# A change to a kernel

A Trainium2 kernel in raw Bass. Each change is traced through the code before it is run; then its result is given, and at the end why.

## The inputs

From the reference program:

~~~python
kernel_name = 'mk_adaln_d1_jaxref_r8_e7e124'
~~~

The reference program's inputs, by name, type and shape:

~~~text
L0_attn_hidden_states: float32 [8, 256, 128]
L0_attn_ln1_g: float32 [128]
L0_attn_ln1_b: float32 [128]
L0_attn_wq: float32 [128, 128]
L0_attn_bq: float32 [128]
L0_attn_wk: float32 [128, 128]
L0_attn_bk: float32 [128]
L0_attn_wv: float32 [128, 128]
L0_attn_bv: float32 [128]
L0_attn_wproj: float32 [128, 128]
L0_attn_bproj: float32 [128]
L0_attn_ln2_g: float32 [128]
L0_attn_ln2_b: float32 [128]
L0_attn_w1: float32 [128, 512]
L0_attn_b1: float32 [512]
L0_attn_w2: float32 [512, 128]
L0_attn_b2: float32 [128]
L0_ffn_Wg: float32 [8, 128, 128]
L0_ffn_Wu: float32 [8, 128, 128]
L0_ffn_Wd: float32 [8, 128, 128]
L0_ffn_Wr: float32 [128, 8]
L0_ffn_temperature: float32 [1]
L0_c: float32 [8, 128]
L0_wmod: float32 [128, 768]
~~~

## The kernel

This version passes the check below. Parts that the changes do not touch are left out, as marked.

~~~python
import struct
from contextlib import ExitStack
import concourse.bass as bass
from concourse import mybir
from concourse.alu_op_type import AluOpType as ALU
F32 = mybir.dt.float32
BF16 = mybir.dt.bfloat16
F32R = mybir.dt.float32r
ACT = mybir.ActivationFunctionType
AX_X = mybir.AxisListType.X
P = 128
B, S, D = 8, 256, 128
TPB = S // P
NT = B * TPB
NH, HD = 16, 8
H2 = NH // 2
WIN = 64
PAD = WIN // 4
LINE = S + 2 * PAD
# ... lines 20 to 23 left out
FF = 4
E = 8
GT = 4
NG = NT // GT
# ... lines 28 to 38 left out
def build(nc, x, wqkvp, w1, w2, wg, wu, wd, wr, temp, c_t, wmod, cols, rows, ident, alpha, vmask,
          earlier, out):
    ctx = ExitStack()
    def sb(name, shape, dt=F32):
        return ctx.enter_context(nc.sbuf_tensor(name, shape, dt))
    def sem(name):
        return ctx.enter_context(nc.semaphore(name))
    ahead_by = {}
    def counts_from(s, n):
        ahead_by[s.name] = n
        return s
    def after(s, n):
        return (max(n, 0) if isinstance(n, int) else n) + ahead_by.get(s.name, 0)
    def apart(eng):
        eng.sem_inc(waits_met, 1)
    def ds(i, n):
        return slice(i, i + n) if isinstance(i, int) else bass.ds(i, n)
    with ctx:
        wa = sb("wa", [P, 4, D])
        w1s = sb("w1s", [P, FF, P])
        w2s = sb("w2s", [P, FF, D])
        wgs = sb("wgs", [P, E, P])
        wus = sb("wus", [P, E, P])
        wds = sb("wds", [P, E, D])
        wrs = sb("wrs", [P, E])
        temps = sb("temps", [P, 1])
        rtemp = sb("rtemp", [P, 1])
        cts = sb("cts", [P, B])
        wms = sb("wms", [P, 6, D])
        col = sb("col", [P, 7 + FF])
        row = sb("row", [P, 2, D])
        idf = sb("idf", [P, P])
        idb = sb("idb", [P, P], BF16)
# ... lines 72 to 77 stand in the diff
        scb = sb("scb", [P, B, P])
        modb = sb("modb", [P, B, 4, D])
        modt = sb("modt", [P, 2, B])
        xs = sb("xs", [P, NT, D])
        res = sb("res", [P, NT, D])
        st = sb("st", [P, GT, 6])
        mv = sb("mv", [P, GT, 2])
        ve = sb("ve", [P, GT])
        rs = sb("rs", [P, GT])
        xh = sb("xh", [P, TPB, D])
        h1 = sb("h1", [P, TPB, D])
        x1h = sb("x1h", [P, TPB, D])
        x1t = [sb(f"x1t{i}", [P, LINE]) for i in range(2)]
        x1v = [sb(f"x1v{i}", [P, LINE]) for i in range(2)]
        qk = sb("qk", [P, 2, LINE])
        qkr = sb("qkr", [P, 2, LINE])
        parts = sb("parts", [P, 3, 2, LINE], BF16)
        nm = sb("nm", [P, 8, H2])
        mp = sb("mp", [P, 2, 4 * H2], BF16)
        mt = sb("mt", [2 * 4 * H2, P], BF16)
        prob = [sb(f"prob{i}", [P, H2, 2, WIN]) for i in range(2)]
        pvs = sb("pvs", [P, 4, P])
        rsum = sb("rsum", [P, NH, 2])
        fac = sb("fac", [P, NH, 2])
        ctxn = sb("ctxn", [P, 2, 2, D])
        ctxt = sb("ctxt", [P, S])
        xh2 = [sb(f"xh2{i}", [P, GT, D]) for i in range(2)]
        h2t = sb("h2t", [P, NT * P])
        gt = sb("gt", [P, FF, GW])
        resb = sb("resb", [P, GT, D])
        comb = sb("comb", [P, GT, D])
        h3t = sb("h3t", [P, NT * P])
        rt = [sb(f"rt{i}", [P, NT, E]) for i in range(5)]
        rc = [sb(f"rc{i}", [P, NT, E, E]) for i in range(2)]
        rsm = [sb(f"rsm{i}", [P, NT]) for i in range(3)]
        sg = [sb(f"sg{i}", [P, GW]) for i in range(2)]
        hh = [sb(f"hh{i}", [P, GW]) for i in range(E)]
        acc = sb("acc", [P, GT, D])
        fin = sb("fin", [P, GT, D])
        with ExitStack() as attention:
            vb = [attention.enter_context(nc.sbuf_tensor(f"vb{i}", [P, 2, NH, 2, 2, VC], F32)) for i in range(2)]
            qst = [[attention.enter_context(nc.sbuf_tensor(f"qst{i}{eo}", [P, H2, S], BF16)) for eo in range(2)]
                   for i in range(2)]
            kst = [attention.enter_context(nc.sbuf_tensor(f"kst{i}", [P, H2, LINE], BF16)) for i in range(2)]
        wpart = sb("wpart", [P, 2, E, P], F32R)
        wrest = sb("wrest", [P, 2, E, P], F32R)
        h3part = sb("h3part", [P, NT * P], F32R)
        h3rest = sb("h3rest", [P, NT * P], F32R)
        bk = [ctx.enter_context(nc.psum_tensor(f"bank{i}", [P, 512], F32)) for i in range(8)]
        psa, psb, (psv, pst), (w0b, w1b) = bk[0:2], bk[2:4], bk[4:6], bk[6:8]
        scr = nc.dram_tensor("stack_scratch", [B, P, TERMS, 2, LINE], BF16, kind="Internal").ap()
        scr_rows = scr.rearrange("b (r h d) t k n -> b r k (d t) h n", r=2, h=H2)
        waits_met = sem("waits_met")
        x_first, x_rest = sem("x_first"), sem("x_rest")
        c_loaded, small_loaded, wa_loaded = sem("c_loaded"), sem("small_loaded"), sem("wa_loaded")
        late_loaded = sem("late_loaded")
# ... lines 134 to 139 stand in the diff
        mod_ready = sem("mod_ready")
        modt_done, modt_ready = sem("modt_done"), sem("modt_ready")
        ln_dve, ln_pool = sem("ln_dve"), sem("ln_pool")
        xt_done = sem("xt_done")
        x1t_ready = sem("x1t_ready")
        x1v_ready = sem("x1v_ready")
        qk_done, qk_ready = sem("qk_done"), sem("qk_ready")
        parts_step = sem("parts_step")
        q_written, k_written = sem("q_written"), sem("k_written")
        stack_ready = sem("stack_ready")
        v_done, v_ready = sem("v_done"), sem("v_ready")
        a_done, max_done = sem("a_done"), sem("max_done")
        mp_step = sem("mp_step")
        mt_done, mt_ready = sem("mt_done"), sem("mt_ready")
        mrow_ready = sem("mrow_ready")
        b_done, exp_done = sem("b_done"), sem("exp_done")
        pv_done = sem("pv_done")
        pvs_ready, pt_done = sem("pvs_ready"), sem("pt_done")
        norm_step = sem("norm_step")
        ctx_done, ctxt_ready = sem("ctx_done"), sem("ctxt_ready")
        proj_done, att_ready = sem("proj_done"), sem("att_ready")
        ln2_step, ln2_root = sem("ln2_step"), sem("ln2_root")
        gate_step = sem("gate_step")
        xh2_ready = sem("xh2_ready")
        t2_done, h2t_ready = sem("t2_done"), sem("h2t_ready")
        w1_done, gelu_done = sem("w1_done"), sem("gelu_done")
        w2_done = sem("w2_done")
        resb_ready = sem("resb_ready")
        comb_step = sem("comb_step")
        ln3_step, ln3_root = sem("ln3_step"), sem("ln3_root")
# ... lines 170 to 180 left out
        ahead = [att_ready, ctxt_ready, proj_done, ctx_done, norm_step, exp_done, pv_done, pvs_ready, pt_done,
                 h2t_ready, t2_done]
        for s in ahead:
            counts_from(s, 1)
        counts_from(out_stored, 16)
        def finish(eng, g):
            eng.wait_ge(acc_step, after(acc_step, GT * E * (g + 1)))
            eng.wait_ge(out_stored, after(out_stored, 16 * g))
            gb = modb[:, ds(2 * g, 2), GB:GB + 1, :].broadcast_to([P, 2, TPB, D])
# ... lines 190 to 194 left out
        def group_normed(norm, prep, ahead):
            return None if norm else 0 if prep else 1 if ahead else 2
# ... lines 197 to 203 left out
            step(B - 1, 1, False, False, False)
        @block.sync
        def _(sp):
            def write_parts(b):
                sp.wait_ge(parts_step, after(parts_step, 3 * (b + 1)))
                apart(sp)
                dst = scr[ds(b, 1)].rearrange("b p t k n -> (b p) t k n")
                for t0, n, k, src in ((0, 3, 0, parts[:, 0:1, 0, :].broadcast_to([P, 3, LINE])),
                                      (3, 2, 0, parts[:, 1:2, 0, :].broadcast_to([P, 2, LINE])),
                                      (5, 1, 0, parts[:, 2:3, 0, :]),
                                      (0, 3, 1, parts[:, :, 1, :]),
                                      (3, 2, 1, parts[:, 0:2, 1, :]),
                                      (5, 1, 1, parts[:, 0:1, 1, :])):
                    sp.dma_start(dst[:, t0:t0 + n, k, :], src).then_inc((q_written, k_written)[k], 16)
            def read_stacks(b, n):
                sp.wait_ge(b_done, after(b_done, 8 * (b - 1)))
                apart(sp)
                for k, stack, written, cols in ((0, qst[n][0], q_written, slice(0, S)),
                                                (1, kst[n], k_written, slice(0, LINE)),
                                                (0, qst[n][1], q_written, slice(LINE - S, LINE))):
                    sp.wait_ge(written, after(written, 48 * (b + 1)))
                    apart(sp)
                    for r in range(2):
                        src = scr_rows[ds(b, 1), r, k, :, :, cols].rearrange("b r h n -> (b r) h n")
                        sp.dma_start(stack[64 * r:64 * r + ROWS], src).then_inc(stack_ready, 16)
            def write_mrow(b, n, hf):
                sp.wait_ge(mt_ready, after(mt_ready, 2 * b + hf + 1))
                apart(sp)
                for par in range(2):
                    for part in range(2):
# ... lines 234 to 240 stand in the diff
            for dst, src in ((col, cols), (row, rows.rearrange("o (r d) -> o r d", r=2).broadcast_to([P, 2, D])),
                             (idf, ident)):
                sp.dma_start(dst[:], src).then_inc(small_loaded, 16)
            sp.dma_start(xs[:, 2:NT], x_v[:, 2:NT]).then_inc(x_rest, 16)
            sp.dma_start(wa[:], wqkvp.rearrange("p (c d) -> p c d", c=4)).then_inc(wa_loaded, 16)
            for dst, src in ((alph, alpha), (vmsk, vmask)):
                sp.dma_start(dst[:], src).then_inc(small_loaded, 16)
            write_parts(0)
            sp.wait_ge(ones_ready, after(ones_ready, 4))
            read_stacks(0, 0)
# ... lines 251 to 263 stand in the diff
                    write_mrow(b + 1, 1 - n, 0)
# ... lines 265 to 270 stand in the diff
                sp.wait_ge(fin_step, after(fin_step, 2 * g + 2))
                apart(sp)
                sp.dma_start(out_v[:, ds(GT * g, GT)], fin[:]).then_inc(out_stored, 16)
# ... lines 274 to 279 stand in the diff
                    pe.wait_ge(mod_ready, after(mod_ready, 2 * (b - 1)))
                pe.matmul(bank[:], scb[:, b, :], wms[:, 0:4, :], start=True, stop=True).then_inc(mod_done, 1)
            def transpose_x(b):
                pe.wait_ge(ln_dve, after(ln_dve, 14 * (b + 1)))
                for k in range(TPB):
                    m = pe.transpose(w0b[:, k * P:(k + 1) * P], x1h[:, k, :], idf[:])
                m.then_inc(xt_done, 1)
            def project_qk(b, n):
                pe.wait_ge(x1t_ready, after(x1t_ready, 2 * (b + 1)))
                pe.matmul(w0b[:, 0:LINE], wa[:, 0, :], x1t[n][:], start=True, stop=True)
                pe.matmul(w1b[:, 0:LINE], wa[:, 1, :], x1t[n][:], start=True, stop=True
                          ).then_inc(qk_done, 1)
            def project_v(b, n, eo):
                pe.wait_ge(x1v_ready, after(x1v_ready, b + 1))
                for sel in range(2):
                    j, at = 2 * eo + sel, 32 * eo + P * sel
                    m = pe.matmul(w0b[:, j * P:(j + 1) * P], x1v[n][:, at:at + P], wa[:, 2, :],
                                  start=True, stop=True)
                m.then_inc(v_done, 1)
            def spans(g):
                eo, par, sel = g // 4, g // 2 % 2, g % 2
                return par, [(half, 32 * (4 * sel + 2 * half + eo)) for half in range(2)]
            def scores_a(b, n, g):
                pe.wait_ge(stack_ready, after(stack_ready, 96 * (b + 1)))
                if g == 0:
                    pe.wait_ge(mt_ready, after(mt_ready, 2 * b))
                else:
                    pe.wait_ge(max_done, after(max_done, 8 * b + g - 1))
                apart(pe)
                par, halves = spans(g)
                eo = g // 4
                rows_ = slice(64 * par, 64 * par + ROWS)
# ... lines 312 to 317 left out
            def scores_b(b, n, g):
# ... lines 319 to 324 left out
                rows_ = slice(64 * par, 64 * par + MROWS)
# ... lines 326 to 336 left out
            def probs_v(b, n, gp):
# ... lines 338 to 342 left out
                for hg in range(2):
                    for sel in range(2):
                        for ct in range(4):
                            h2, at = 4 * hg + ct, S * par + P * hg + WIN * sel
                            m = pe.matmul(psv[32 * ct:32 * ct + 32, at:at + WIN],
# ... lines 348 to 356 left out
            def gather_context(b):
                pe.wait_ge(norm_step, after(norm_step, 6 * (b + 1)))
                for eo in range(2):
                    for half in range(2):
                        at = 32 * eo + WIN * half
                        dst = w1b[:, at:at + 2 * P].rearrange("p (s q) -> p s q", s=2)[:, :, 0:WIN]
                        m = pe.matmul(dst, ctxn[:, eo, half, :], idf[:], start=(eo == half == 0), stop=True,
                                      skip_group_check=True)
                m.then_inc(ctx_done, 1)
            def project_out(b):
                pe.wait_ge(ctxt_ready, after(ctxt_ready, b + 1))
                for k in range(TPB):
                    m = pe.matmul(w1b[:, k * P:(k + 1) * P], ctxt[:, k * P:(k + 1) * P], wa[:, 3, :],
                                  start=True, stop=True)
                m.then_inc(proj_done, 1)
            def turn_tokens(g):
# ... lines 373 to 375 left out
                elif g == 1:
# ... lines 377 to 382 left out
            def first(g, c):
                pe.wait_ge(h2t_ready, after(h2t_ready, g + 1))
                if g:
                    pe.wait_ge(gelu_done, after(gelu_done, FF * (g - 1) + c + 1))
                elif c < 2:
                    pe.wait_ge(exp_done, after(exp_done, 8 * B))
                elif c == 2:
                    pe.wait_ge(norm_step, after(norm_step, 6 * B))
                pe.matmul(bk[2 + c][:], w1s[:, c, :], h2t[:, GW * g:GW * (g + 1)], start=True, stop=True
                          ).then_inc(w1_done, 1)
            for s in ahead:
                pe.sem_inc(s, 1)
            pe.sem_inc(out_stored, 16)
            pe.wait_ge(c_loaded, after(c_loaded, 32))
            modulation(0, bk[0])
            modulation(1, bk[1])
            pe.wait_ge(sc_step, after(sc_step, 3))
            for j in range(2):
                m = pe.matmul(w0b[:, B * j:B * j + B], wms[:, 4 + j, :], sce[:, 3, :], start=True, stop=True)
            m.then_inc(modt_done, 1)
            modulation(2, bk[2])
            pe.wait_ge(small_loaded, after(small_loaded, 80))
            pe.wait_ge(wa_loaded, after(wa_loaded, 16))
            pe.wait_ge(consts, after(consts, 2))
            pe.wait_ge(modt_ready, after(modt_ready, 2))
            transpose_x(0)
            project_qk(0, 0)
            modulation(3, bk[3])
            pe.wait_ge(qk_ready, after(qk_ready, 4))
            transpose_x(1)
            project_qk(1, 1)
            modulation(4, bk[4])
            pe.wait_ge(qk_ready, after(qk_ready, 8))
            project_v(0, 0, 0)
            project_v(0, 0, 1)
            for g in range(5):
                scores_a(0, 0, g)
            transpose_m(0, 0, w1b)
            for g in range(5, 8):
                scores_a(0, 0, g)
            pe.wait_ge(v_ready, after(v_ready, 4))
            project_v(1, 1, 0)
            project_v(1, 1, 1)
            modulation(5, bk[5])
            modulation(6, bk[4])
            pe.wait_ge(mt_ready, after(mt_ready, 1))
            modulation(7, w1b)
            scores_b(0, 0, 0)
            scores_b(0, 0, 1)
            pe.wait_ge(mod_ready, after(mod_ready, 2 * B))
            def step(b, n, norm, prep, ahead):
                def a(g):
                    if ahead:
                        scores_a(b + 1, 1 - n, g)
                scores_b(b, n, 2)
                pe.wait_ge(max_done, after(max_done, 8 * (b + 1)))
                transpose_m(b, 1, psa[0])
# ... lines 440 to 445 stand in the diff
                    transpose_x(b + 2)
                a(2)
                if not ahead:
                    turn_tokens(0)
                probs_v(b, n, 1)
                if prep:
                    pe.wait_ge(att_ready, after(att_ready, b))
                    project_qk(b + 2, n)
                a(3)
# ... lines 455 to 460 stand in the diff
                        pe.wait_ge(qk_ready, after(qk_ready, 4 * (b + 3)))
                    else:
                        pe.wait_ge(v_ready, after(v_ready, 4 * (b + 2)))
                        pe.wait_ge(att_ready, after(att_ready, b))
                    transpose_m(b + 1, 0, w1b)
                else:
# ... lines 467 to 474 stand in the diff
                probs_v(b, n, 3)
                if ahead:
                    scores_b(b + 1, 1 - n, 0)
                else:
                    pe.wait_ge(late_loaded, after(late_loaded, 128))
                    first(0, 0)
                if prep:
                    project_v(b + 2, n, 0)
                    project_v(b + 2, n, 1)
                if ahead:
                    pe.wait_ge(mt_ready, after(mt_ready, 2 * b + 3))
                else:
                    first(0, 1)
# ... lines 488 to 493 stand in the diff
                else:
                    first(0, 2)
                project_out(b)
            steps(pe, step)
            def second(g, c):
                if c == 0 and g:
                    pe.wait_ge(comb_step, after(comb_step, 3 * g - 2))
                pe.wait_ge(gelu_done, after(gelu_done, FF * g + c + 1))
                for k in range(GT):
                    m = pe.matmul(bk[6][:, k * P:(k + 1) * P], gt[:, c, k * P:(k + 1) * P], w2s[:, c, :],
                                  start=(c == 0 and k == 0), stop=(c == FF - 1), skip_group_check=True)
                m.then_inc(w2_done, 1)
            def turn_normed(g, bank):
                pe.wait_ge(ln3_step, after(ln3_step, 13 * (g + 1)))
                if g < 2:
                    pe.wait_ge(h2t_ready, after(h2t_ready, NG))
                for k in range(GT):
                    m = pe.transpose(bank[:, k * P:(k + 1) * P], xh2[g % 2][:, k, :], idf[:])
                m.then_inc(t3_done, 1)
            def router(g):
                pe.wait_ge(h3t_ready, after(h3t_ready, 4 * (g + 1)))
                for k in range(GT):
                    t = GT * g + k
                    m = pe.matmul(bk[7][:, E * t:E * t + E], h3t[:, t * P:(t + 1) * P], wrs[:], start=True, stop=True)
                m.then_inc(router_done, 1)
            def by_parts(bank, w, g, e):
                tokens, tokens_rest = h3part[:, ds(GW * g, GW)], h3rest[:, ds(GW * g, GW)]
                pe.matmul(bank[:], wpart[:, w, e, :], tokens_rest, start=True, stop=False)
                pe.matmul(bank[:], wrest[:, w, e, :], tokens, start=False, stop=False)
                return pe.matmul(bank[:], wpart[:, w, e, :], tokens, start=False, stop=True)
            def gate_up(g, e):
# ... lines 525 to 528 left out
                by_parts(bk[e % 2], 0, g, e).then_inc(gate_done, 1)
                pe.wait_ge(hh_ready, after(hh_ready, u - 1))
                by_parts(bk[2 + e % 2], 1, g, e).then_inc(up_done, 1)
            def down(u, e):
                pe.wait_ge(hh_ready, after(hh_ready, u + 1))
                pe.wait_ge(acc_step, after(acc_step, GT * (u - 1)))
                for k in range(GT):
                    m = pe.matmul(bk[4 + e % 2][:, k * P:(k + 1) * P], hh[e][:, k * P:(k + 1) * P], wds[:, e, :],
# ... lines 537 to 539 left out
            for g in range(NG):
                for c in range(FF):
# ... lines 542 to 548 left out
                elif g < NG - 1:
# ... lines 550 to 553 left out
            for u in range(E * NG):
# ... lines 555 to 557 left out
                if u == 1:
                    turn_normed(NG - 2, bk[4])
                elif u == 3:
                    router(NG - 2)
                elif u == E + 3:
                    turn_normed(NG - 1, bk[6])
                elif u == E + 5:
                    router(NG - 1)
        @block.scalar
        def _(act):
            def copy_mod(b, bank):
                act.wait_ge(mod_done, after(mod_done, b + 1))
                act.activation(modb[:, ds(b, 1), CA, :], bank[:, 0:D], ACT.Identity, bias=1.0).then_inc(mod_ready, 1)
                act.activation(modb[:, ds(b, 1), SA:, :], bank[:, D:4 * D], ACT.Copy).then_inc(mod_ready, 1)
            def copy_xt(b, n):
                act.wait_ge(xt_done, after(xt_done, b + 1))
                act.wait_ge(qk_done, after(qk_done, b - 1))
                act.activation(x1t[n][:, PAD:PAD + S], w0b[:, 0:S], ACT.Identity, bias=col[:, LN1B:LN1B + 1],
                               scale=col[:, LN1G:LN1G + 1]).then_inc(x1t_ready, 1)
                ends = w0b[:, 0:2 * (S - PAD)].rearrange("p (a c) -> p a c", a=2)[:, :, 0:PAD]
# ... lines 578 to 580 left out
                act.activation(pads[:, 1, LINE // 2 - PAD:], ends[:, 1, :], ACT.Identity,
                               bias=col[:, LN1B:LN1B + 1], scale=col[:, LN1G:LN1G + 1]).then_inc(x1t_ready, 1)
            def copy_qk(b):
# ... lines 584 to 587 left out
                act.activation(qk[:, 0, :], w0b[:, 0:LINE], ACT.Identity, bias=bqs[:], scale=SCALE
                               ).then_inc(qk_ready, 1)
                act.activation(parts[:, 0, 0, :], w0b[:, 0:LINE], ACT.Identity, bias=bqs[:], scale=SCALE
                               ).then_inc(qk_ready, 1)
                act.activation(qk[:, 1, :], w1b[:, 0:LINE], ACT.Identity, bias=col[:, BK:BK + 1]
                               ).then_inc(qk_ready, 1)
                act.activation(parts[:, 0, 1, :], w1b[:, 0:LINE], ACT.Identity, bias=col[:, BK:BK + 1]
                               ).then_inc(qk_ready, 1)
            def copy_v(b, n):
                act.wait_ge(v_done, after(v_done, 2 * (b + 1)))
                act.wait_ge(pv_done, after(pv_done, 4 * (b - 1)))
                for eo in range(2):
                    for half in range(2):
                        p = slice(WIN * half, WIN * half + WIN)
                        src = w0b[p, 2 * P * eo:2 * P * (eo + 1)].rearrange("p (s h d) -> p s h d", s=2, d=HD)
                        dst = vb[n][p, eo, :, :, half, 0:HD].rearrange("p h s d -> p s h d")
                        act.activation(dst, src, ACT.Copy).then_inc(v_ready, 1)
            def exp(b, n, g):
                act.wait_ge(b_done, after(b_done, 8 * b + g + 1))
                act.wait_ge(pv_done, after(pv_done, 4 * b + g // 2 - 1))
                act.activation(prob[g // 2 % 2][:, :, g % 2, :], psb[g % 2][:].rearrange("p (h q) -> p h q", h=H2),
                               ACT.Exp).then_inc(exp_done, 1)
            def copy_pv(b, eo):
                act.wait_ge(pv_done, after(pv_done, 4 * b + 2 * eo + 2))
                act.wait_ge(pt_done, after(pt_done, 2 * b + eo))
                act.activation(pvs[:], psv[:].rearrange("p (k q) -> p k q", q=P), ACT.Copy).then_inc(pvs_ready, 1)
            def copy_h2t(g):
                act.wait_ge(t2_done, after(t2_done, g + 1))
                act.activation(h2t[:, GW * g:GW * (g + 1)], psa[g % 2][:], ACT.Identity,
                               bias=col[:, LN2B:LN2B + 1], scale=col[:, LN2G:LN2G + 1]).then_inc(h2t_ready, 1)
            act.wait_ge(c_loaded, after(c_loaded, 32))
            act.activation(sce[:, 0, :], cts[:], ACT.Exp, scale=-1.0).then_inc(sc_exp, 1)
            copy_mod(0, bk[0])
            copy_mod(1, bk[1])
            act.wait_ge(modt_done, after(modt_done, 1))
            act.activation(modt[:, 0, :], w0b[:, 0:B], ACT.Copy).then_inc(modt_ready, 1)
            act.activation(modt[:, 1, :], w0b[:, B:2 * B], ACT.Identity, bias=1.0).then_inc(modt_ready, 1)
            copy_mod(2, bk[2])
            act.wait_ge(small_loaded, after(small_loaded, 80))
            act.wait_ge(consts, after(consts, 10))
            act.wait_ge(consts_pool, after(consts_pool, 5))
            copy_xt(0, 0)
            copy_qk(0)
            copy_mod(3, bk[3])
            copy_xt(1, 1)
            copy_qk(1)
            copy_mod(4, bk[4])
            copy_v(0, 0)
            copy_v(1, 1)
            copy_mod(5, bk[5])
            copy_mod(6, bk[4])
            copy_mod(7, w1b)
            exp(0, 0, 0)
            exp(0, 0, 1)
            def step(b, n, norm, prep, ahead):
                exp(b, n, 2)
                exp(b, n, 3)
                if prep:
                    copy_xt(b + 2, n)
                if not ahead:
                    copy_h2t(0)
                copy_pv(b, 0)
                if prep:
                    copy_qk(b + 2)
                exp(b, n, 4)
                exp(b, n, 5)
                if not ahead:
                    copy_h2t(1)
                exp(b, n, 6)
                exp(b, n, 7)
                copy_pv(b, 1)
                if not ahead:
                    copy_h2t(2)
                if ahead:
                    exp(b + 1, 1 - n, 0)
                act.wait_ge(ctx_done, after(ctx_done, b + 1))
                act.wait_ge(proj_done, after(proj_done, b))
                act.activation(ctxt[:], w1b[:, PAD:PAD + S], ACT.Identity, bias=col[:, BV:BV + 1]
                               ).then_inc(ctxt_ready, 1)
                if ahead:
                    exp(b + 1, 1 - n, 1)
                if prep:
                    copy_v(b + 2, n)
            steps(act, step)
            def copy_h3t(g, bank):
                act.wait_ge(t3_done, after(t3_done, g + 1))
                for j in range(2):
                    b = 2 * g + j
                    for dst in (h3t[:, S * b:S * (b + 1)], h3part[:, S * b:S * (b + 1)]):
                        act.activation(dst, bank[:, S * j:S * (j + 1)], ACT.Identity, bias=modt[:, 0, b:b + 1],
                                       scale=modt[:, 1, b:b + 1]).then_inc(h3t_ready, 1)
            def weight_part(i):
                w, e = i // 2, E // 2 * (i % 2)
                act.activation(wpart[:, w, e:e + E // 2, :], (wgs, wus)[w][:, e:e + E // 2, :],
                               ACT.Copy).then_inc(wpart_ready, 1)
            def silu(u, e):
                act.wait_ge(gate_done, after(gate_done, u + 1))
                act.wait_ge(hh_ready, after(hh_ready, u - 1))
                act.activation(sg[e % 2][:], bk[e % 2][:], ACT.Silu).then_inc(silu_done, 1)
            for g in range(NG):
                for c in range(FF):
                    act.wait_ge(w1_done, after(w1_done, FF * g + c + 1))
                    act.wait_ge(w2_done, after(w2_done, FF * (g - 1) + c + 1))
                    act.activation(gt[:, c, :], bk[2 + c][:], ACT.Gelu, bias=col[:, B1 + c:B1 + c + 1]
                                   ).then_inc(gelu_done, 1)
                    if g == 0 and c == 3:
                        act.wait_ge(late_loaded, after(late_loaded, 128))
# ... lines 695 to 703 left out
            def routing_exps(part, j):
                tiles = slice(*ROUTED[part])
                act.wait_ge(rt_step, after(rt_step, RT_ALL * part + (RT_DIST if j else 1)))
                for dst, factor in ((2, -1.0 / 0.1), (3, -1.0 / 0.3)) if j else ((1, -1.0),):
                    act.activation(rt[dst][:, tiles], rt[0][:, tiles], ACT.Exp, scale=factor).then_inc(rt_exp, 1)
            routing_exps(0, 0)
            routing_exps(0, 1)
            for e in range(E):
                silu(e, e)
                if e == 1:
                    copy_h3t(NG - 2, bk[4])
            for e in range(E):
                silu(E + e, e)
                if e == 4:
                    copy_h3t(NG - 1, bk[6])
                elif e == 6:
                    routing_exps(1, 0)
                elif e == 7:
# ... lines 722 to 726 left out
        def _(pool):
            def root(dst, src, n, s):
                pool.tensor_tensor(dst, src, mhalf[:, 0:n], ALU.pow).then_inc(s, 1)
            def two(ap):
                return ap.rearrange("p (o d) -> p o d", o=1).broadcast_to([P, TPB, D])
            def first_root_x(b):
                pool.wait_ge(ln_dve, after(ln_dve, 14 * b + 5))
                root(rs[:, 0:TPB], ve[:, 0:TPB], TPB, ln_pool)
            def norm_x(b):
                pool.wait_ge(ln_dve, after(ln_dve, 14 * b + 7))
                pool.wait_ge(mod_ready, after(mod_ready, 2 * (b + 1)))
                pool.tensor_tensor(h1[:], xh[:], modb[:, ds(b, 1), CA, :].broadcast_to([P, TPB, D]), ALU.mult
                                   ).then_inc(ln_pool, 1)
                pool.wait_ge(ln_pool, after(ln_pool, 5 * b + 2))
                pool.tensor_tensor(h1[:], h1[:], modb[:, ds(b, 1), SA, :].broadcast_to([P, TPB, D]), ALU.add
                                   ).then_inc(ln_pool, 1)
                pool.wait_ge(ln_pool, after(ln_pool, 5 * b + 3))
                pool.tensor_tensor(res[:, ds(TPB * b, TPB), :], h1[:], two(row[:, 0, :]), ALU.add
                                   ).then_inc(ln_pool, 1)
            def second_root_x(b):
                pool.wait_ge(ln_dve, after(ln_dve, 14 * b + 12))
                root(rs[:, 0:TPB], ve[:, 0:TPB], TPB, ln_pool)
            def root_tokens(g):
                pool.wait_ge(ln2_step, after(ln2_step, 9 * (g + 1)))
                root(rs[:, 0:GT], ve[:, 0:GT], GT, ln2_root)
            def copy_x1v(b, n):
                pool.wait_ge(x1t_ready, after(x1t_ready, 2 * (b + 1)))
                pool.wait_ge(v_done, after(v_done, 2 * (b - 1)))
                apart(pool)
                pool.tensor_copy(x1v[n][:, PAD:PAD + S], x1t[n][:, PAD:PAD + S]).then_inc(x1v_ready, 1)
            def cut_m(b, hf):
                pool.wait_ge(max_done, after(max_done, 8 * b + 4 * hf + 4))
                pool.wait_ge(mt_done, after(mt_done, 2 * b + hf))
                apart(pool)
                src = nm[:, 4 * hf:4 * hf + 4, :].rearrange("p (a s) h -> p a h s", a=2)
                high, low = [mp[:, part, :].rearrange("p (a h s) -> p a h s", a=2, s=2) for part in range(2)]
# ... lines 763 to 768 stand in the diff
            pool.memset(vb[0][:], 0.0).then_inc(consts_pool, 1)
            pool.memset(vb[1][:], 0.0).then_inc(consts_pool, 1)
            pool.wait_ge(consts_pool, after(consts_pool, 5))
            pool.wait_ge(small_loaded, after(small_loaded, 80))
            first_root_x(0)
            norm_x(0)
            second_root_x(0)
            first_root_x(1)
            norm_x(1)
            second_root_x(1)
            copy_x1v(0, 0)
            first_root_x(2)
            norm_x(2)
            second_root_x(2)
            copy_x1v(1, 1)
            cut_m(0, 0)
            cut_m(0, 1)
            def step(b, n, norm, prep, ahead):
                group = group_normed(norm, prep, ahead)
                if norm:
                    first_root_x(b + 3)
                if ahead:
                    cut_m(b + 1, 0)
                if group is not None:
                    root_tokens(group)
                if prep:
                    copy_x1v(b + 2, n)
                if norm:
                    norm_x(b + 3)
                    second_root_x(b + 3)
                if ahead:
                    cut_m(b + 1, 1)
            steps(pool, step)
            def token_rest(g):
                pool.wait_ge(h3t_ready, after(h3t_ready, 4 * (g + 1)))
                tokens = slice(GW * g, GW * (g + 1))
                pool.tensor_tensor(h3rest[:, tokens], h3t[:, tokens], h3part[:, tokens].bitcast(F32), ALU.subtract
                                   ).then_inc(h3rest_ready, 1)
            def weight_rest(i):
                w, e = i // 2, E // 2 * (i % 2)
                pool.wait_ge(wpart_ready, after(wpart_ready, i + 1))
                pool.tensor_tensor(wrest[:, w, e:e + E // 2, :], (wgs, wus)[w][:, e:e + E // 2, :],
                                   wpart[:, w, e:e + E // 2, :].bitcast(F32), ALU.subtract).then_inc(wrest_ready, 1)
            def bias_residual(g):
                pool.wait_ge(comb_step, after(comb_step, 3 * g - 2))
                pool.tensor_tensor(resb[:], res[:, GT * g:GT * (g + 1), :],
                                   row[:, 1:2, :].broadcast_to([P, GT, D]), ALU.add).then_inc(resb_ready, 1)
# ... lines 816 to 839 left out
        def _(dve):
# ... lines 841 to 850 left out
            def standard(dst, src, mean, r):
                return dve.tensor_scalar(dst, src, mean, r, ALU.subtract, ALU.mult)
# ... lines 853 to 868 left out
            def spread_sc(b0, n):
                dve.tensor_copy(scb[:, b0:b0 + n, :],
                                sce[:, 3, b0:b0 + n].rearrange("p (b o) -> p b o", o=1).broadcast_to([P, n, P])
# ... lines 872 to 886 left out
            def copy_mt(b, hf):
                dve.wait_ge(mt_done, after(mt_done, 2 * b + hf + 1))
                dve.wait_ge(mrow_ready, after(mrow_ready, 64 * (2 * b + hf)))
                dve.tensor_copy(mt[:], (psa[0] if hf else w1b)[0:64, 0:64].bitcast(BF16)).then_inc(mt_ready, 1)
            def normalise(b, eo):
# ... lines 892 to 897 left out
                dve.tensor_tensor(fac[:], rsum[:], alph[:, eo:eo + 1, :].broadcast_to([P, NH, 2]), ALU.mult
# ... lines 899 to 901 left out
                dst = ctxn[:, eo, :, :].rearrange("p f (h d) -> p h f d", d=HD)
                f = fac[:].rearrange("p h (f o) -> p h f o", o=1)
                dve.tensor_tensor(dst, sums[:, :, :, 0:HD], f.broadcast_to([P, NH, 2, HD]), ALU.mult
                                  ).then_inc(norm_step, 1)
            def attention_out(b):
# ... lines 907 to 909 left out
                dve.tensor_tensor(tiles, w1b[:, 0:S].rearrange("p (k d) -> p k d", k=TPB), tiles, ALU.add
# ... lines 911 to 921 left out
            def gate(c):
                dve.wait_ge(mod_ready, after(mod_ready, 2 * B))
# ... lines 924 to 955 left out
            for n in range(2):
                for half in range(2):
                    p = slice(WIN * half, WIN * half + WIN)
                    for sel in range(2):
                        dve.tensor_copy(vb[n][p, :, :, sel, half, HD],
                                        vmsk[p, :, sel:sel + 1].broadcast_to([WIN, 2, NH])).then_inc(consts, 1)
# ... lines 962 to 980 left out
            def step(b, n, norm, prep, ahead):
                def maxima_next(g):
                    if ahead:
                        maxima(b + 1, g)
                copy_mt(b, 1)
                group = group_normed(norm, prep, ahead)
# ... lines 987 to 999 left out
                if ahead:
# ... lines 1001 to 1006 left out
                if not ahead:
# ... lines 1008 to 1017 left out
                if not ahead:
# ... lines 1019 to 1022 left out
            def combine(g):
                dve.wait_ge(w2_done, after(w2_done, FF * (g + 1)))
                dve.wait_ge(resb_ready, after(resb_ready, g + 1))
                tiles = xs[:, GT * g:GT * (g + 1), :]
                dve.tensor_tensor(comb[:], bk[6][:].rearrange("p (k d) -> p k d", k=GT), resb[:], ALU.add
                                  ).then_inc(comb_step, 1)
                dve.wait_ge(comb_step, after(comb_step, 3 * g + 1))
                ga = modb[:, 2 * g:2 * g + 2, GA:GA + 1, :].broadcast_to([P, 2, TPB, D])
# ... lines 1031 to 1048 left out
            def product(u, e):
# ... lines 1050 to 1052 left out
                dve.tensor_tensor(hh[e][:], sg[e % 2][:], bk[2 + e % 2][:], ALU.mult).then_inc(hh_ready, 1)
            def per_token(t, shape):
                return t.rearrange("p (t o) -> p t o", o=1).broadcast_to(shape)
            def route(part, step):
# ... lines 1057 to 1063 left out
                if step == 1:
                    dve.wait_ge(router_done, after(router_done, -(-t1 // GT)))
                    logits = bk[7][:, E * t0:E * t1].rearrange("p (t e) -> p t e", e=E)
                    m = dve.tensor_scalar(z, logits, rtemp[:], None, ALU.mult)
                elif step == 2:
                    dve.wait_ge(rt_exp, after(rt_exp, 3 * part + 1))
                    m = dve.tensor_scalar(ex, ex, 1.0, None, ALU.add)
                elif step == 3:
                    m = dve.reciprocal(inh, ex)
                elif step == 4:
                    m = dve.tensor_scalar(ex, inh, ZONE_LOW, None, ALU.is_ge)
                elif step == 5:
                    m = dve.tensor_scalar(wz, inh, ZONE_MID, None, ALU.subtract)
                elif step == RT_DIST:
                    m = dve.scalar_tensor_tensor(out=z, in0=wz, scalar=-1.0, in1=wz, op0=ALU.mult, op1=ALU.max)
                elif step == 7:
                    m = dve.scalar_tensor_tensor(out=ex, in0=inh, scalar=ZONE_HIGH, in1=ex, op0=ALU.is_le,
                                                 op1=ALU.mult)
                elif step == 8:
                    dve.wait_ge(rt_exp, after(rt_exp, 3 * part + 3))
                    m = dve.tensor_tensor(wz, wz, ex, ALU.mult)
                elif step == 9:
                    m = dve.tensor_reduce(sum_z, wz, AX_X, ALU.add)
                elif step == 10:
                    fb_e = fb.rearrange("p t (e o) -> p t e o", o=1).broadcast_to(by_pair)
                    fb_f = fb.rearrange("p t (o f) -> p t o f", o=1).broadcast_to(by_pair)
                    m = dve.tensor_tensor(larger, fb_f, fb_e, ALU.subtract)
                elif step == 11:
                    before = earl[:].rearrange("p (o e) f -> p o e f", o=1).broadcast_to(by_pair)
                    m = dve.scalar_tensor_tensor(out=equal, in0=larger, scalar=0.0, in1=before, op0=ALU.is_ge,
                                                 op1=ALU.mult)
                elif step == 12:
                    m = dve.scalar_tensor_tensor(out=larger, in0=larger, scalar=0.0, in1=equal, op0=ALU.is_gt,
                                                 op1=ALU.max)
                elif step == 13:
                    m = dve.tensor_reduce(rank, larger, AX_X, ALU.add)
                elif step == 14:
                    m = dve.scalar_tensor_tensor(out=fb, in0=rank, scalar=1.5, in1=fb, op0=ALU.is_lt, op1=ALU.mult)
                elif step == 15:
                    m = dve.tensor_reduce(sum_1, fb, AX_X, ALU.add)
                elif step == 16:
                    m = dve.tensor_scalar(sum_1, sum_1, 1e-8, None, ALU.max)
                elif step == 17:
                    m = dve.reciprocal(sum_2, sum_1)
                elif step == 18:
                    m = dve.tensor_tensor(fb, fb, per_token(sum_2, by_e), ALU.mult)
                elif step == 19:
                    m = dve.tensor_scalar(sum_1, sum_z, 1e-8, None, ALU.is_lt)
                elif step == 20:
                    m = dve.tensor_scalar(sum_2, sum_z, 1e-8, None, ALU.is_ge)
                elif step == 21:
                    m = dve.tensor_tensor(fb, fb, per_token(sum_1, by_e), ALU.mult)
                elif step == 22:
                    m = dve.tensor_tensor(wz, wz, per_token(sum_2, by_e), ALU.mult)
                elif step == 23:
                    m = dve.tensor_tensor(wz, wz, fb, ALU.add)
                elif step == 24:
                    m = dve.tensor_reduce(sum_z, wz, AX_X, ALU.add)
                elif step == 25:
                    m = dve.tensor_scalar(sum_z, sum_z, 1e-8, None, ALU.max)
                elif step == 26:
                    m = dve.reciprocal(sum_1, sum_z)
                elif step == RT_ALL:
                    m = dve.tensor_tensor(wz, wz, per_token(sum_1, by_e), ALU.mult)
                m.then_inc(rt_step, 1)
            def accumulate(g, e, beside=range(0)):
# ... lines 1130 to 1134 left out
                for k in range(GT):
                    src, w = bk[4 + e % 2][:, k * P:(k + 1) * P], rt[2][:, ds(GT * g + k, 1), e]
                    if e == 0:
                        dve.tensor_scalar(acc[:, k, :], src, w, None, ALU.mult).then_inc(acc_step, 1)
                    else:
                        dve.scalar_tensor_tensor(out=acc[:, k, :], in0=src, scalar=w, in1=acc[:, k, :], op0=ALU.mult,
# ... lines 1141 to 1143 left out
            dve.wait_ge(late_loaded, after(late_loaded, 128))
            dve.reciprocal(rtemp[:], temps[:]).then_inc(consts, 1)
# ... lines 1146 to 1165 left out
            for u in range(E, E * NG):
                if u == E + 1:
                    ln3_stats(NG - 1)
                elif u == E + 2:
                    ln3_out(NG - 1)
                elif u == 2 * E + LAG:
# ... lines 1172 to 1177 left out
    first = E * (NG - 1)
    if u < first:
        return range(u - LAG, u - LAG + 1) if u >= LAG else range(0)
    done = [first - LAG + n for n in CATCH_UP]
    return range(done[u - first], done[u - first + 1])
CATCH_UP = (0, 1, 3, 4, 6, 7, 9, 11, LAG + E)
ROUTED = ((0, NT // 2), (NT // 2, NT))
RT_DIST = 6
RT_ALL = 27
FIRST_ROUTING = (9, 10, 11, 12, 13, 15, 20, 24)
SECOND_ROUTING = {13: range(1, 2), 14: range(2, 5), 15: range(5, 8), 16: range(8, 11), 17: range(11, 13),
                  18: range(13, 16), 19: range(16, 20), 20: range(20, 24), 21: range(24, 28)}
def kernel(**inputs):
    import numpy as np
    import concourse.bacc as bacc
    from concourse.bass_utils import run_bass_kernel_spmd
    a = {k.removeprefix("L0_").removeprefix("attn_").removeprefix("ffn_"): np.asarray(v)
         for k, v in inputs.items()}
    ramp = np.linspace(0.0, 1.0, WIN // 2, dtype=np.float32)
    alpha = np.ones((2, WIN, 2, 2), np.float32)
    vmask = np.ones((P, 2, 2), np.float32)
    for sel in range(2):
        for eo in range(2):
            for half in range(2):
                w = 4 * sel + 2 * half + eo
                if w > 0:
                    alpha[sel, :WIN // 2, eo, half] = ramp
                if w < S // (WIN // 2) - 1:
                    alpha[sel, WIN // 2:, eo, half] = 1 - ramp
    vmask[:PAD, 0, 0] = 0
# ... lines 1208 to 1216 stand in the diff
                          *a["b1"].reshape(FF, P)], axis=1),
        "rows": np.concatenate([a["bproj"], a["b2"]])[None],
        "ident": np.eye(P, dtype=np.float32),
        "alpha": alpha.reshape(P, 2, 2),
        "vmask": vmask,
        "earlier": np.tril(np.ones((E, E), np.float32), -1)[None],
    }
    arrays = {f"in_{k}": np.ascontiguousarray(v) for k, v in arrays.items()}
    nc = bacc.Bacc("TRN2", target_bir_lowering=False, num_devices=1)
    args = [nc.dram_tensor(k, v.shape, mybir.dt.from_np(v.dtype), kind="ExternalInput").ap()
            for k, v in arrays.items()]
    args.append(nc.dram_tensor("out_x", (B, S, D), F32, kind="ExternalOutput").ap())
    build(nc, *args)
    return run_bass_kernel_spmd(nc, [arrays], core_ids=[0]).results[0]["out_x"]
~~~

## The check

Each version is built for the chip and then run in the instruction-level simulator with its race detector on. The run must end, and the outputs must be finite and agree with the reference within bounds. A version can fail by a data race, a semaphore race, a deadlock, NaN or inf, wrong values, a read of memory that it has not written, or a refusal by the build. The simulator fills memory that was never written with NaN and refuses most reads of bytes that still belong to an earlier tile. The race detector takes semaphore waits and drains, with what follows from them, as order. Queue order serves between TensorE's matmuls and transposes, except in the row-tile case below; on another engine it does not order a compute instruction's write after an earlier compute instruction's read, whatever the distance. It also counts as data races, when nothing orders them, two engines on one PSUM bank and 32-partition quadrant, reads included; two matmuls from different row tiles of one tiling mode into one bank and quadrant; and two Pool instructions in which different Q7 cores both read or both write the same 16 partitions, the cores being counted from each operand's start partition. A wait on an engine's compute instruction covers its earlier compute instructions. Most reads of SBUF or PSUM bytes last written under another tensor's name are refused, padding included.

## Change 1, to the kernel above

~~~diff
--- before.py
+++ after.py
@@ -72,6 +72,7 @@
         alph = sb("alph", [P, 2, 2])
         vmsk = sb("vmsk", [P, 2, 2])
         earl = sb("earl", [P, E, E])
+        ones = sb("ones", [P, S], BF16)
         bqs = sb("bqs", [P, 1])
         mhalf = sb("mhalf", [P, NT])
         sce = sb("sce", [P, 4, B])
@@ -134,6 +135,7 @@
         consts = sem("consts")
         consts_pool = sem("consts_pool")
         ones_ready = sem("ones_ready")
+        warm_ready = sem("warm_ready")
         sc_step, sc_exp = sem("sc_step"), sem("sc_exp")
         scb_ready = sem("scb_ready")
         mod_done = sem("mod_done")
@@ -234,7 +236,7 @@
                         r, at = 64 * par + ROWS + part, 32 * part + 16 * par
                         sp.dma_start(qst[n][hf][r:r + 1].rearrange("o h (s q) -> o (h s) q", s=2),
                                      mt[at:at + 16, :]).then_inc(mrow_ready, 16)
-            x_v = x.rearrange("b (k p) d -> p (b k) d", p=P)
+            x_v = x.rearrange("p (t d) -> p t d", t=NT)
             sp.dma_start(xs[:, 0:2], x_v[:, 0:2]).then_inc(x_first, 16)
             sp.dma_start(cts[:], c_t).then_inc(c_loaded, 16)
             sp.dma_start(wms[:], wmod.rearrange("p (c d) -> p c d", c=6)).then_inc(c_loaded, 16)
@@ -251,13 +253,15 @@
             write_parts(1)
             write_mrow(0, 0, 0)
             read_stacks(1, 1)
-            for dst, src in ((w1s, w1.rearrange("p (c d) -> p c d", c=FF)),
-                             (w2s, w2.rearrange("(c p) d -> p c d", p=P)),
-                             (wgs, wg.rearrange("e p i -> p e i")), (wus, wu.rearrange("e p i -> p e i")),
-                             (wds, wd.rearrange("e p i -> p e i")), (wrs, wr),
-                             (temps, temp.rearrange("(o n) -> o n", o=1).broadcast_to([P, 1])),
-                             (earl, earlier.rearrange("o e f -> o e f").broadcast_to([P, E, E]))):
-                sp.dma_start(dst[:], src).then_inc(late_loaded, 16)
+            def load_late():
+                for dst, src in ((w1s, w1.rearrange("p (c d) -> p c d", c=FF)),
+                                 (w2s, w2.rearrange("p (c d) -> p c d", c=FF)),
+                                 (wgs, wg.rearrange("p (e i) -> p e i", e=E)),
+                                 (wus, wu.rearrange("p (e i) -> p e i", e=E)),
+                                 (wds, wd.rearrange("p (e d) -> p e d", e=E)), (wrs, wr),
+                                 (temps, temp.rearrange("(o n) -> o n", o=1).broadcast_to([P, 1])),
+                                 (earl, earlier.rearrange("o e f -> o e f").broadcast_to([P, E, E]))):
+                    sp.dma_start(dst[:], src).then_inc(late_loaded, 16)
             def step(b, n, norm, prep, ahead):
                 write_mrow(b, n, 1)
                 if ahead:
@@ -265,6 +269,8 @@
                 if prep:
                     write_parts(b + 2)
                     read_stacks(b + 2, n)
+                elif ahead:
+                    load_late()
             steps(sp, step)
             out_v = out.rearrange("b (k p) d -> p (b k) d", p=P)
             with sp.Fori(0, NG) as g:
@@ -274,6 +280,9 @@
             sp.wait_ge(out_stored, after(out_stored, 16 * NG))
         @block.tensor
         def _(pe):
+            def keep_busy(n):
+                for _ in range(n):
+                    pe.matmul(psv[:, S:2 * S], ones[:, 0:P], ones[:], start=True, stop=True)
             def modulation(b, bank):
                 pe.wait_ge(scb_ready, after(scb_ready, 1 if b < 2 else 2))
                 if b == 6:
@@ -440,6 +449,7 @@
                 probs_v(b, n, 0)
                 scores_b(b, n, 3)
                 a(0)
+                keep_busy(3)
                 a(1)
                 if prep:
                     pe.wait_ge(v_ready, after(v_ready, 4 * (b + 2)))
@@ -455,6 +465,7 @@
                 turn_sums(b, 0)
                 scores_b(b, n, 4)
                 scores_b(b, n, 5)
+                keep_busy(3)
                 a(4)
                 if ahead:
                     if prep:
@@ -467,8 +478,10 @@
                     turn_tokens(1)
                 probs_v(b, n, 2)
                 scores_b(b, n, 6)
+                keep_busy(4)
                 a(5)
                 scores_b(b, n, 7)
+                keep_busy(3)
                 a(6)
                 if not ahead:
                     turn_tokens(2)
@@ -488,6 +501,7 @@
                     pe.wait_ge(att_ready, after(att_ready, b))
                 a(7)
                 turn_sums(b, 1)
+                keep_busy(8)
                 gather_context(b)
                 if ahead:
                     scores_b(b + 1, 1 - n, 1)
@@ -763,6 +777,7 @@
                 pool.tensor_copy(high, src).then_inc(mp_step, 1)
                 pool.wait_ge(mp_step, after(mp_step, 4 * b + 2 * hf + 1))
                 pool.tensor_tensor(low, src, high, ALU.subtract).then_inc(mp_step, 1)
+            pool.memset(ones[:], 1.0).then_inc(warm_ready, 1)
             pool.memset(mhalf[:], -0.5).then_inc(consts_pool, 1)
             pool.memset(x1v[0][:], 0.0).then_inc(consts_pool, 1)
             pool.memset(x1v[1][:], 0.0).then_inc(consts_pool, 1)
@@ -1208,9 +1223,11 @@
     vmask[P - PAD:, 1, 1] = 0
     wmod = a["wmod"].reshape(D, 6, D)[:, [1, 0, 2, 5, 3, 4], :].reshape(D, 6 * D)
     arrays = {
-        "x": a["hidden_states"],
+        "x": a["hidden_states"].reshape(NT, P, D).transpose(1, 0, 2).reshape(P, NT * D),
         "wqkvp": np.concatenate([a["wq"], a["wk"], a["wv"], a["wproj"]], axis=1),
-        "w1": a["w1"], "w2": a["w2"], "wg": a["Wg"], "wu": a["Wu"], "wd": a["Wd"], "wr": a["Wr"],
+        "w1": a["w1"], "w2": a["w2"].reshape(FF, P, D).transpose(1, 0, 2).reshape(P, FF * D),
+        "wg": a["Wg"].transpose(1, 0, 2).reshape(P, E * P), "wu": a["Wu"].transpose(1, 0, 2).reshape(P, E * P),
+        "wd": a["Wd"].transpose(1, 0, 2).reshape(P, E * D), "wr": a["Wr"],
         "temp": a["temperature"],
         "c_t": a["c"].T, "wmod": wmod,
         "cols": np.stack([a["ln1_g"], a["ln1_b"], a["bq"], a["bk"], a["bv"], a["ln2_g"], a["ln2_b"],
~~~

### Trace

1. The diff, hunk by hunk.
 - SBUF tensor `ones` [P, 256] BF16, 512 B per partition.
 - Semaphore `warm_ready`.
 - `x_v` now views `x` as "p (t d) -> p t d".
 - The eight late loads become `load_late()`, with new views of w2, wg, wu and wd.
 - SP's `step` calls it under `elif ahead`.
 - PE helper `keep_busy(n)`: n bf16 matmuls into `psv[:, S:2 * S]`, bank 4, columns 256 to 511.
 - Calls: 3 between `a(0)` and `a(1)`; 3 after `scores_b(b, n, 5)`; 4 after `scores_b(b, n, 6)`; 3 after `scores_b(b, n, 7)`; 8 after `turn_sums(b, 1)`.
 - Pool: memset of `ones`, placed first.
 - Host: x, w2, wg, wu, wd reshaped.

2. Space. Large items in KiB, taking GW as GT*P = 512: weights with wa 18, wms 3, scb 4, modb 16, xs and res 16, xh/h1/x1h 3, x1t and x1v 4.5, qk/qkr/parts 7.9, prob 8, pvs/ctxn/ctxt 5, xh2 4, h2t 8, gt 8, resb/comb 4, h3t 8, rt/rc 10.5, sg/hh 20, acc/fin 4. With small ones this is near 156. The scoped group is qst 16, kst 9 and vb near 16 if VC is 16, so 41, larger than the 32 of wpart to h3rest. The total is near 197 against about 208 usable in the Trainium skill's SBUF page. Half a KiB fits. `ones` sits before both overlaid groups, so it shifts them together.

3. Operands of `keep_busy`. Stationary `ones[:, 0:P]` is [128, 128] and moving `ones[:]` is [128, 256], both bf16 in SBUF. The output is [128, 256] fp32: 1024 B inside one 2 KiB bank. Each value is 128.0, finite. Legal.

4. Who writes `ones` before PE reads it? Pool: `pool.memset(ones[:], 1.0).then_inc(warm_ready, 1)`. No printed line waits on `warm_ready`. Is the read unordered? The memset precedes the memsets that raise `consts_pool` to 5. ACT does `act.wait_ge(consts_pool, after(consts_pool, 5))` before `copy_xt(0, 0)`, which increments `x1t_ready`. PE waits on that in `project_qk(0, 0)`. PE also waits directly on Pool's `x1v_ready` in `project_v(0, 0, 0)`. A wait on an engine's compute instruction covers its earlier compute instructions, so the memset is ordered before the first `step` on PE. `warm_ready` is only incremented once and no wait can be met wrongly.

5. Bank 4 before the first step. It took modulations 4 and 6, read by ACT's `copy_mod`. PE performs `pe.wait_ge(mod_ready, after(mod_ready, 2 * B))`, i.e. 16, before `steps`. Those reads are finished.

6. Bank 4 inside a step, b = 0. `probs_v(b, n, 0)` writes psv at `S * par + ...`; taking par as gp % 2, that is columns 0 to 255. The first `keep_busy(3)` writes 256 to 511, after which `probs_v(b, n, 1)` overwrites that half. ACT's reader is `copy_pv(b, 0)`, waiting for pv_done 4b+2, i.e. 2, so after both. Can a filler fall between probs_v 1 and that read? The next filler comes after `turn_sums(b, 0)`, `scores_b` 4 and 5. `turn_sums` has its body left out; it must consume `pvs`, which ACT publishes through `pvs_ready` after the full psv copy. With that wait, the second filler is after the read.

7. Second half. `probs_v(b, n, 2)` fills columns 0 to 255 and the fillers of 4 and 3 touch 256 to 511. `probs_v(b, n, 3)` then rewrites the upper half and `copy_pv(b, 1)` waits for 4b+4. The 8 fillers follow `turn_sums(b, 1)`, hence its copy. In the next step the first filler of b+1 is later still in PE order. A middle b = 4 repeats this with counts 18 and 20.

8. Do the fillers harm accumulation? The Trainium skill's PSUM page says a starting matmul clears written bits over the whole bank in the touched quadrants, data untouched, and sets bits for its columns. An open group in psv would be broken, and a later write without start would add 128. The start flags of `probs_v` are left out (lines 348 on). Its visible loop names a distinct output per (hg, sel, ct): four 32-row blocks, four 64-column positions, 16 disjoint regions, with one printed matmul each and contraction over all 128 partitions. No repeated output is seen, so nothing open spans calls. The filler also contracts over all 128 rows, so it shares the row tile position and no row-tile conflict arises. `scores_a` and `scores_b`, which use 64-row offsets, write psa and psb.

9. Last step, b = 7. Does `first(0, 2)`, which writes `bk[4]`, meet a filler? It is issued after `keep_busy(8)` on PE and starts afresh over 512 columns; Gelu reads after `w1_done`. Before it, `first(0, 0)` and `first(0, 1)` use banks 2 and 3. `turn_tokens` results are read from psa. `gather_context` writes bank 7, and `normalise` takes the turned sums, which belong to pst, bank 5. No reader of bank 4 stands beside the 8 fillers.

10. `load_late`. It needs a step with prep false and ahead true. With b+2 < 8 for prep and b+1 < 8 for ahead that is b = 6 alone. The body of `steps` is partly left out, but the flags' use (`b + 2`, `b + 1`) fixes it. Eight DMAs of 16 give 128, equal to the waits. Could SP be stuck ahead of it? It passes `write_mrow(7, 0, 0)`, needing mt_ready 15, which comes from `transpose_m(b + 1, 0, w1b)` in PE's step 6. PE waits for `late_loaded` only in the branch without ahead, b = 7, and ACT and DVE after their steps. No cycle. The destinations are not overlaid with other tensors and are loaded once.

11. Layouts. x: (8, 256, 128) to (16, 128, 128), transposed to [p, t, d] with t = 2b+k, same as the old "(b k)". w2: row c*128+p goes to [p, c, d], as before. wg, wu, wd: [e, p, i] to [p, e, i], flattened and split with e=E. The widths are 2048, 512 and 1024 for x, w2 and each expert array, matching the views. `out_v` is unchanged. Values stay equal.

12. Weighing. The riskiest new access is the filler write to columns 256 to 511 of bank 4 beside `copy_pv`. It is closed by the `pvs_ready` dependency ahead of each `turn_sums`, and by `probs_v` 1 and 3 rewriting the half. The residual doubt is the unseen start flag there. The unwaited `warm_ready` is covered through `consts_pool` and `x1v_ready`. A pass is expected.

Verdict before the run: it passes the check (chance of passing: 87 in 100).

### Result

The version passed the check. It also gave the right result on a Trainium2 chip.

## Why change 1 passed

A near version failed with a data race:

~~~text
PsumBankConflict: PSUM bank conflict (core 0): PE WRITE(bank7) and the earlier Activation READ(bank7) both use PSUM bank 7, partitions 0-31, and nothing orders them: the earlier instruction is Activation instruction #53 and engine PE is only synchronized with Activation instructions through #49.
Prior Instruction I-4041 : ACT Activation out=[dt.bfloat16@parts_set+288:[[1728, 128], [1, 288]]] in=[dt.float32@bank7_set:[[512, 128], [1, 288]], dt.float32@col_set+3:[[11, 128], [1, 1]], 1, 0] func=ActivationFunctionType.Identity  update:S[qk_ready]++1
[cut]
~~~

From that version to this one:

~~~diff
--- before.py
+++ after.py
@@ -73,5 +73,5 @@
         vmsk = sb("vmsk", [P, 2, 2])
         earl = sb("earl", [P, E, E])
-        ones = sb("ones", [P, P], BF16)
+        ones = sb("ones", [P, S], BF16)
         bqs = sb("bqs", [P, 1])
         mhalf = sb("mhalf", [P, NT])
@@ -281,7 +281,7 @@
         @block.tensor
         def _(pe):
-            def keep_busy(n, cols=slice(LINE, LINE + P)):
+            def keep_busy(n):
                 for _ in range(n):
-                    pe.matmul(w1b[:, cols], ones[:], ones[:], start=True, stop=True)
+                    pe.matmul(psv[:, S:2 * S], ones[:, 0:P], ones[:], start=True, stop=True)
             def modulation(b, bank):
                 pe.wait_ge(scb_ready, after(scb_ready, 1 if b < 2 else 2))
@@ -435,7 +435,6 @@
             modulation(5, bk[5])
             modulation(6, bk[4])
-            pe.wait_ge(mod_ready, after(mod_ready, 12))
-            modulation(7, bk[5])
             pe.wait_ge(mt_ready, after(mt_ready, 1))
+            modulation(7, w1b)
             scores_b(0, 0, 0)
             scores_b(0, 0, 1)
@@ -652,5 +651,5 @@
             copy_mod(5, bk[5])
             copy_mod(6, bk[4])
-            copy_mod(7, bk[5])
+            copy_mod(7, w1b)
             exp(0, 0, 0)
             exp(0, 0, 1)
~~~

The new filler matmuls write `psv[:, S:2 * S]`, bank 4. The place most open to a break is that write beside ACT's `copy_pv`, which reads all of `psv`. PE issues the later fillers after `turn_sums`, which by inference works on `pvs`; ACT publishes that copy through `pvs_ready`. The body of `turn_sums`, its wait included, is left out. `probs_v` 1 and 3 then rewrite the upper half before the next copy. Before the first step, `pe.wait_ge(mod_ready, after(mod_ready, 2 * B))` ends ACT's reads of bank 4.

The near version put the fillers at `w1b[:, cols]`, bank 7, columns 288 to 415. The message names a PE write to bank 7 against ACT's read of bank 7 into `parts`, the last activation of `copy_qk`, with PE synchronized only through Activation #49 while the read is #53. That read covers columns 0 to 287, so the bytes are disjoint; the bank and quadrant decide, by the check and by the Trainium skill's PSUM page. Likely the filler after `scores_b(b, n, 5)` is the writer: `project_qk(b + 2, n)` comes before it, the wait on `qk_ready` after it. In bank 4 no `copy_qk` read exists.

The trace in hindsight. Steps 5 to 7 decided it: they follow bank 4's readers against each filler. One detail is false: step 10 names `write_mrow(7, 0, 0)`. The last step is `step(B - 1, 1, ...)` and n alternates, so b = 6 has n = 0 and the call `write_mrow(b + 1, 1 - n, 0)` is `write_mrow(7, 1, 0)`; the `mt_ready` count of 15 and the conclusion stand. Steps 6 and 7 rest on the wait inside `turn_sums`, which is left out, and step 8 on the unseen start flags of `probs_v`; step 2's total assumes GW and VC. The pass settles these for the simulator, and the reported right result on the chip agrees. Step 4's unwaited `warm_ready` is covered by `x1v_ready` and `consts_pool`, as stated.

To carry over. When dummy matmuls are added to keep TensorE busy, list every other engine's reads and writes of the chosen PSUM bank and quadrant, disjoint columns included, and find what orders each of them with the dummy writes before and after it, such as a PE wait between the access and the next dummy write, and the other engine's wait on a later PE compute instruction, as `copy_pv` waits on `pv_done`.
